# A change to a kernel

A Trainium2 kernel in raw Bass. Each change is traced through the code before it is run; then its result is given, and at the end why.

## The reference

~~~python
import numpy as np
import jax
import jax.numpy as jnp
def _softmax(x, axis=-1):
    return jax.nn.softmax(x, axis=axis)
def _gelu(x):
    return jax.nn.gelu(x, approximate=True)
def _silu(x):
    return jax.nn.silu(x)
def _sigmoid(x):
    return jax.nn.sigmoid(x)
def _layernorm(x, axis=-1, eps=1e-05):
    m = jnp.mean(x, axis=axis, keepdims=True)
    v = jnp.var(x, axis=axis, keepdims=True)
    return (x - m) / jnp.sqrt(v + eps)
def _scatter_add(tgt, idx, src, axis=0):
    return tgt.at[idx].add(src)
def _segment_sum(src, seg, n):
    return jax.ops.segment_sum(src, seg, n)
kernel_name = 'mk_seq_postln_d1_jaxref_r8_f42381'
def setup_inputs(seed: int=0):
    np.random.seed(seed)
    _w = jnp.asarray
    def _L0_attn_setup():
        import jax, jax.numpy as jnp
        import numpy as np
        HIDDEN = 512
        NUM_HEADS = 32
        HEAD_DIM = HIDDEN // NUM_HEADS
        def _fp8_roundtrip(x):
            return x.astype(jnp.float8_e4m3fn).astype(jnp.float32)
        key = jax.random.key(seed)
        ks = jax.random.split(key, 10)
        B, S = (2, 512)
        hidden_states = jax.random.normal(ks[0], (B, S, HIDDEN), dtype=jnp.float32)
        scale = 0.02
        def lin(kw, kb):
            w = jax.random.normal(kw, (HIDDEN, HIDDEN), dtype=jnp.float32) * scale
            b = jax.random.normal(kb, (HIDDEN,), dtype=jnp.float32) * scale
            return (w, b)
        wq, bq = lin(ks[1], ks[2])
        wk, bk = lin(ks[3], ks[4])
        wv, bv = lin(ks[5], ks[6])
        wl, bl = lin(ks[7], ks[8])
        wq, bq = (_fp8_roundtrip(wq), _fp8_roundtrip(bq))
        wk, bk = (_fp8_roundtrip(wk), _fp8_roundtrip(bk))
        wv, bv = (_fp8_roundtrip(wv), _fp8_roundtrip(bv))
        return {'hidden_states': hidden_states, 'wq': wq, 'bq': bq, 'wk': wk, 'bk': bk, 'wv': wv, 'bv': bv, 'wl': wl, 'bl': bl}
    _L0_attn_in = _L0_attn_setup()
    def _L0_ffn_setup():
        import jax, jax.numpy as jnp
        import numpy as np
        NF4_CODE = jnp.array([-1.0, -0.6961928009986877, -0.5250730514526367, -0.39491748809814453, -0.28444138169288635, -0.18477343022823334, -0.09105003625154495, 0.0, 0.07958029955625534, 0.16093020141124725, 0.24611230194568634, 0.33791524171829224, 0.44070982933044434, 0.5626170039176941, 0.7229568362236023, 1.0], dtype=jnp.float32)
        BLOCKSIZE = 64
        def nf4_quant_dequant(w):
            shape = w.shape
            flat = w.reshape(-1, BLOCKSIZE)
            absmax = jnp.max(jnp.abs(flat), axis=1, keepdims=True)
            normalized = flat / jnp.where(absmax == 0, 1.0, absmax)
            bounds = (NF4_CODE[:-1] + NF4_CODE[1:]) * 0.5
            idx = jnp.searchsorted(bounds, normalized)
            return (NF4_CODE[idx] * absmax).reshape(shape)
        key = jax.random.key(seed)
        k1, k2, k3, kx = jax.random.split(key, 4)
        D, H = (512, 1376)
        scale = 0.02
        w1 = jax.random.normal(k1, (H, D), jnp.float32) * scale
        w2 = jax.random.normal(k2, (H, D), jnp.float32) * scale
        w3 = jax.random.normal(k3, (D, H), jnp.float32) * scale
        x = jax.random.normal(kx, (2, 256, D), jnp.float32)
        return {'x': x, 'w1': w1, 'w2': w2, 'w3': w3}
    _L0_ffn_in = _L0_ffn_setup()
    _d = {'L0_attn_hidden_states': _L0_attn_in['hidden_states'], 'L0_attn_wq': _L0_attn_in['wq'], 'L0_attn_bq': _L0_attn_in['bq'], 'L0_attn_wk': _L0_attn_in['wk'], 'L0_attn_bk': _L0_attn_in['bk'], 'L0_attn_wv': _L0_attn_in['wv'], 'L0_attn_bv': _L0_attn_in['bv'], 'L0_attn_wl': _L0_attn_in['wl'], 'L0_attn_bl': _L0_attn_in['bl'], 'L0_ffn_w1': _L0_ffn_in['w1'], 'L0_ffn_w2': _L0_ffn_in['w2'], 'L0_ffn_w3': _L0_ffn_in['w3']}
    _x0 = _d['L0_attn_hidden_states']
    _d['L0_attn_hidden_states'] = jax.random.normal(jax.random.fold_in(jax.random.key(seed), 1), (4, 512, 512), dtype=_x0.dtype)
    del _x0
    return _d
def reference(L0_attn_hidden_states, L0_attn_wq, L0_attn_bq, L0_attn_wk, L0_attn_bk, L0_attn_wv, L0_attn_bv, L0_attn_wl, L0_attn_bl, L0_ffn_w1, L0_ffn_w2, L0_ffn_w3):
    def _L0_attn_ref(hidden_states, wq, bq, wk, bk, wv, bv, wl, bl):
        import jax, jax.numpy as jnp
        import numpy as np
        HIDDEN = 512
        NUM_HEADS = 32
        HEAD_DIM = HIDDEN // NUM_HEADS
        def _fp8_roundtrip(x):
            return x.astype(jnp.float8_e4m3fn).astype(jnp.float32)
        B, S, E = hidden_states.shape
        H, D = (NUM_HEADS, HEAD_DIM)
        q = (hidden_states @ wq.T + bq).reshape(B, S, H, D)
        k = (hidden_states @ wk.T + bk).reshape(B, S, H, D)
        v = (hidden_states @ wv.T + bv).reshape(B, S, H, D)
        latent = hidden_states @ wl.T + bl
        scores = jnp.einsum('bshd,bstd->bsht', q, k) / np.sqrt(D).astype(np.float32)
        probs = jax.nn.softmax(scores, axis=-1)
        context = jnp.einsum('bsht,bstd->bshd', probs, v).reshape(B, S, E)
        return context
    def _L0_ffn_ref(x, w1, w2, w3):
        import jax, jax.numpy as jnp
        import numpy as np
        NF4_CODE = jnp.array([-1.0, -0.6961928009986877, -0.5250730514526367, -0.39491748809814453, -0.28444138169288635, -0.18477343022823334, -0.09105003625154495, 0.0, 0.07958029955625534, 0.16093020141124725, 0.24611230194568634, 0.33791524171829224, 0.44070982933044434, 0.5626170039176941, 0.7229568362236023, 1.0], dtype=jnp.float32)
        BLOCKSIZE = 64
        def nf4_quant_dequant(w):
            shape = w.shape
            flat = w.reshape(-1, BLOCKSIZE)
            absmax = jnp.max(jnp.abs(flat), axis=1, keepdims=True)
            normalized = flat / jnp.where(absmax == 0, 1.0, absmax)
            bounds = (NF4_CODE[:-1] + NF4_CODE[1:]) * 0.5
            idx = jnp.searchsorted(bounds, normalized)
            return (NF4_CODE[idx] * absmax).reshape(shape)
        dq1 = nf4_quant_dequant(w1)
        dq2 = nf4_quant_dequant(w2)
        dq3 = nf4_quant_dequant(w3)
        gate = jnp.einsum('bsd,hd->bsh', x, dq1)
        up = jnp.einsum('bsd,hd->bsh', x, dq2)
        h = jax.nn.silu(gate) * up
        return jnp.einsum('bsh,dh->bsd', h, dq3)
    x = L0_attn_hidden_states
    x = _layernorm(x + _L0_attn_ref(x, L0_attn_wq, L0_attn_bq, L0_attn_wk, L0_attn_bk, L0_attn_wv, L0_attn_bv, L0_attn_wl, L0_attn_bl), axis=-1)
    x = _layernorm(x + _L0_ffn_ref(x, L0_ffn_w1, L0_ffn_w2, L0_ffn_w3), axis=-1)
    return x
_drawn_inputs = setup_inputs
def setup_inputs(seed=0):
    import zlib
    import numpy as np
    out = dict(_drawn_inputs(seed))
    spreads = {}
    factors = {'L0_attn_wq': 3.195,
     'L0_attn_bq': 8.0,
     'L0_attn_wk': 2.993,
     'L0_attn_bk': 8.0,
     'L0_attn_bv': 8.0}
    for name, (base, spread) in spreads.items():
        noise = np.random.default_rng([zlib.crc32(name.encode()), seed]).standard_normal(out[name].shape)
        drawn = base * np.exp(spread * noise) if base else spread * noise
        out[name] = jnp.asarray(drawn.astype(out[name].dtype))
    for name, factor in factors.items():
        out[name] = (out[name] * factor).astype(out[name].dtype)
    return out
~~~

## The kernel

This version passes the check below. Parts that the changes do not touch are left out, as marked.

~~~python
from contextlib import ExitStack
import numpy as np
import concourse.bass as bass
from concourse import mybir
F32 = mybir.dt.float32
F32R = mybir.dt.float32r
BF16 = mybir.dt.bfloat16
ALU = mybir.AluOpType
ACT = mybir.ActivationFunctionType
AX = mybir.AxisListType
P = 128
NF4 = np.array([-1.0, -0.6961928009986877, -0.5250730514526367, -0.39491748809814453,
                -0.28444138169288635, -0.18477343022823334, -0.09105003625154495, 0.0,
                0.07958029955625534, 0.16093020141124725, 0.24611230194568634,
                0.33791524171829224, 0.44070982933044434, 0.5626170039176941,
                0.7229568362236023, 1.0], dtype=np.float32)
BOUNDS = (NF4[:-1] + NF4[1:]) * np.float32(0.5)
LEVELS = len(BOUNDS)
QBLOCK = 64
EPS = 1e-5
TINY = 1.2e-38
STEEP = float(2.0 ** 64)
def level_bound(i):
    b = BOUNDS[i]
    return float(b if NF4[i + 1] > 0 else np.nextafter(b, np.float32(2.0), dtype=np.float32))
def layer_kernel(nc, x, wq, bq, wk, bk, wv, bv, w1, w2, w3, out):
    B, S, E = x.shape
    T = B * S
    KC = E // P
    H, D = 32, 16
    HID = w1.shape[0]
    NJ = -(-HID // P)
    HLAST = HID - (NJ - 1) * P
    Q4 = 4
    BK, TB = 512, 256
    NBK, NHB = T // BK, T // TB
    TI, GI = TB // Q4, 16
    NG = TI // GI
    GG = NHB * NG
    DV = D + 1
    MV = Q4 * DV
    Q_RUNS = ((0, 3), (0, 2), (0, 1))
    K_RUNS = ((0, 3), (1, 2), (2, 1))
    KS = D * 6
    GROUPS = [range(0, 4), range(4, 8), range(8, NJ)]
    NJG = 4
    STEPS = [(g, b, j) for g in range(len(GROUPS)) for b in range(NBK) for j in GROUPS[g]]
    NS = len(STEPS)
    BLOCK_OF = [g * NBK + b for g, b, _ in STEPS]
    LAST_STEP = [max(s for s in range(NS) if BLOCK_OF[s] == n) for n in range(3 * NBK)]
    FIRST_STEP = [min(s for s in range(NS) if BLOCK_OF[s] == n) for n in range(3 * NBK)]
    def rows_of(j):
        return HLAST if j == NJ - 1 else P
    UNITS = []
    for g, js in enumerate(GROUPS):
        UNITS += [("w", g, j) for j in js] + [("t", g, t) for t in range(2)]
    NU = len(UNITS)
    NU0 = len(GROUPS[0]) + 2
    def valid(g):
        return min(HID, P * (GROUPS[g][-1] + 1)) - P * GROUPS[g][0]
    def even_width(g):
        return -(-valid(g) // QBLOCK) * QBLOCK
    def odd_width(g):
        return -(-(valid(g) + QBLOCK // 2) // QBLOCK) * QBLOCK
    def width(u):
        kind, g, _ = UNITS[u]
        return 2 * E if kind == "w" else even_width(g) + odd_width(g)
    def parts_of(u):
        kind, _, j = UNITS[u]
        return rows_of(j) if kind == "w" else P
    WMAX = max(width(u) for u in range(NU))
    NBMAX = WMAX // QBLOCK
    NY = 3
    xf = x.rearrange("b s e -> (b s) e")
    of = out.rearrange("b s e -> (b s) e")
    w3_pairs = w3.rearrange("(r two) h -> r (two h)", two=2)
    qk_d = nc.dram_tensor("qk_parts", [2, NHB, 3 * E, TB], BF16, kind="Internal").ap()
    v_d = nc.dram_tensor("v_blocks", [NHB, E, TB], F32, kind="Internal").ap()
    x1_d = nc.dram_tensor("x1_parts", [NBK, P, 2, KC, BK], F32, kind="Internal").ap()
    LV_P = [1, 1, 1, 1, 1, 1, 1, 1, 1, 2, 1, 2] * NBK
    LV_P[:4] = [0] * 4
    LV_A = [2] * GG
    LV_F = [(2, 2)] * (8 * NJG) + [(0, 0)] * (NS - 8 * NJG)
    LV_F[:2] = [(0, 2)] * 2
    LV_F[2] = (0, 4)
    LV_F[4:20] = [(2, 3)] * 16
    TURNS = [("w", 0, c) for c in range(KC)] + [("x", 0, c) for c in range(KC)]
    for b in range(NBK):
        if b == 0:
            TURNS += [("w", 1, c) for c in range(KC)] + [("w", 2, c) for c in range(KC)]
        if b + 1 < NBK:
            TURNS += [("x", b + 1, c) for c in range(KC)]
    HEADS = [range(0, 7), range(7, 14), range(14, 21), range(21, 28), range(28, 32)]
    CT_AT = {8 * b + 10: b for b in range(NBK - 1)}
    XT_AT = {8 * b + 13 + k: [("xt", b, 2 * k), ("xt", b, 2 * k + 1)] for b in range(NBK - 1) for k in range(2)}
    for G in range(GG):
        if G in CT_AT:
            TURNS += [("ct", CT_AT[G], k) for k in range(len(HEADS))]
        TURNS += XT_AT.get(G, [])
    TAIL_1 = [("f", 0, s) for s in range(2)]
    TAIL_2 = [("f", u, s) for u in range(1, 3) for s in range(2)]
    TAIL_3 = [("f", u, s) for u in range(3, NU0) for s in range(2)]
    TURNS += TAIL_1 + TAIL_2 + [("ct", NBK - 1, k) for k in range(len(HEADS))] + TAIL_3
    F_TURNS = {0: [("xt", NBK - 1, 0), ("xt", NBK - 1, 1)], 1: [("xt", NBK - 1, 2), ("xt", NBK - 1, 3)]}
# ... lines 105 to 123 left out
    TURN = {key: n for n, key in enumerate(TURNS)}
    HIGH = {key: n for n, key in enumerate(k for k in TURNS if k[0] != "ct")}
    with ExitStack() as both, ExitStack() as proj, ExitStack() as att:
        def sb(name, shape, dt, stack=both):
            return stack.enter_context(nc.sbuf_tensor(name, shape, dt))
        def sem(name):
            return both.enter_context(nc.semaphore(name))
        def bank(name, n):
            return both.enter_context(nc.psum_tensor(name, [P, n, 512], F32))
        ident = sb("ident", [P, P], F32)
        bias = sb("bias", [P, 3, KC], F32)
        bound_b = sb("bound_b", [P, LEVELS], F32)
        half_neg = sb("half_neg", [P, Q4], F32)
        st6 = sb("st6", [P, Q4, 6], F32)
        mv = sb("mv", [P, Q4, 2], F32)
        ve = sb("ve", [P, Q4], F32)
        rstd = sb("rstd", [P, Q4], F32)
        nmr = sb("nmr", [P, Q4], F32)
        crec = sb("crec", [P, 2, 7 * Q4], F32)
        smax = sb("smax", [P, 2, GI], F32)
        nf_max = sb("nf_max", [P, 2, NBMAX], F32)
        nf_den = sb("nf_den", [P, NBMAX], F32)
        nf_rec = sb("nf_rec", [P, NBMAX], F32)
        part = sb("part", [P, T // P, E], F32)
        nf_w = sb("nf_w", [P, 2, WMAX], F32)
        nf_acc = sb("nf_acc", [P, 2, WMAX], F32)
        nf_y = sb("nf_y", [P, NY, WMAX], F32)
        w_hl = [sb(f"w_hl{i}", [P, 2, KC, E], F32R, proj) for i in range(3)]
        x_hl = [sb(f"x_hl{i}", [P, 2, KC, BK], F32R, proj) for i in range(2)]
        qk_p = sb("qk_p", [P, 3, 3, BK], BF16, proj)
        qk_r = sb("qk_r", [P, 3, BK], F32, proj)
        v_t = sb("v_t", [P, 2, BK], F32, proj)
        gap = sb("gap", [P, 256], F32, proj)
        wst = sb("wst", [P, 2, KC, E], F32, proj)
        gap2 = sb("gap2", [P, 256], F32, proj)
        dq0 = sb("dq0", [P, 2 * E * len(GROUPS[0]) + 2 * (even_width(0) + odd_width(0))], F32, proj)
        proj.close()
        st_0 = [sb(n, [KS, H, TB], BF16, att) for n in ("q_st0", "k_st0")]
        st_1 = [sb(n, [KS, H, TB], BF16, att) for n in ("q_st1", "k_st1")]
        stacks = (st_0, st_1)
        ctx = sb("ctx", [MV, H, P], F32, att)
        prob = sb("prob", [P, 2, GI, H], F32, att)
        probT = sb("probT", [P, 2, GI, H], F32, att)
        y_tmp = sb("y_tmp", [P, 2, 7 * Q4 * D], F32, att)
        gap3 = sb("gap3", [P, 128], F32, att)
        x1_st = sb("x1_st", [P, 2, 2, BK], F32R, att)
        v_bd = sb("v_bd", [P, MV, TI], F32, att)
        att.close()
        f1_a = [sb(n, [P, 2, KC, NJG * P], F32R) for n in ("f1_ha", "f1_la")]
        f3_a = [sb(n, [P, NJG, E], F32R) for n in ("f3_ha", "f3_la")]
        x1_hl = [sb(f"x1_hl{i}", [P, 2, KC, BK], F32R) for i in range(2)]
        hid_hl = sb("hid_hl", [P, 2, 2, BK], F32R)
        silu = sb("silu", [P, 2, BK], F32)
        f1_b = [sb(n, [P, 2, KC, NJG * P], F32R) for n in ("f1_hb", "f1_lb")]
        f3_b = [sb(n, [P, NJG, E], F32R) for n in ("f3_hb", "f3_lb")]
        f1, f3 = (f1_a, f1_b), (f3_a, f3_b)
        ps_t = bank("ps_t", 2)
        ps_s = bank("ps_s", 2)
        ps_p = bank("ps_p", 4)
        s_ident = sem("s_ident")
        s_const = sem("s_const")
        s_vzero = sem("s_vzero")
        s_x = [sem(f"s_xin{b}") for b in range(NBK)]
        s_w = [sem(f"s_win{i}") for i in range(3)]
        s_bias = sem("s_bias")
        s_tr = sem("s_tr")
        s_th = sem("s_th")
        s_tl = sem("s_tl")
        s_proj = sem("s_proj")
        s_qh = sem("s_qh")
        s_qr = sem("s_qr")
        s_qm = sem("s_qm")
        s_ql = sem("s_ql")
        s_vev = sem("s_vev")
        s_stq = [sem(f"s_stq{i}") for i in range(3)]
        s_stv = [sem(f"s_stv{i}") for i in range(2)]
        s_ldq = [sem(f"s_ldq{i}") for i in range(2)]
        s_ldk = [sem(f"s_ldk{i}") for i in range(2)]
        s_ldv = sem("s_ldv")
        s_score = sem("s_score")
        s_smax = sem("s_smax")
        s_ssub = sem("s_ssub")
        s_exp = sem("s_exp")
        s_probT = sem("s_probT")
        s_pv = sem("s_pv")
        s_ctx = sem("s_ctx")
        s_crec = sem("s_crec")
        s_y = sem("s_y")
        s_bn = sem("s_bn")
        s_mv = sem("s_mv")
# ... lines 214 to 243 left out
        def wait(eng, s, value):
            if value > 0:
                eng.wait_ge(s, value)
        def of_slot(n, slot, slots):
            return (n - slot + slots - 1) // slots
        def parts_stored(eng, tiles):
            for r in range(3):
                wait(eng, s_stq[r], 32 * of_slot(tiles, r, 3))
        def values_stored(eng, tiles):
            for r in range(2):
                wait(eng, s_stv[r], 16 * of_slot(tiles, r, 2))
        def x1_stored(eng, b):
            for r in range(2):
                eng.wait_ge(s_stx[r], 16 * 2 * (b + 1))
        def slot_of(i, part):
            return part if i == 0 else 2 - part
        def psum_free(eng, tau):
            b, k = divmod(tau, 3 * KC)
            if k < 2 * KC:
                eng.wait_ge(s_qr, 2 * KC * b + k + 1)
            else:
                eng.wait_ge(s_vev, KC * b + k - 2 * KC + 1)
        def down_over(eng, step):
            n = BLOCK_OF[step]
            if step == LAST_STEP[n]:
                eng.wait_ge(s_sum, Q4 * (n + 1))
            else:
                eng.wait_ge(s_down, step + 1 - n)
        def blocks(t):
            return t.rearrange("p (b k) -> p b k", k=QBLOCK)
        def dequantised(u):
            kind, g, k = UNITS[u]
            if u >= NU0:
                return nf_acc[0:parts_of(u), u % 2, 0:width(u)]
            at = 2 * E * k if kind == "w" else 2 * E * len(GROUPS[0]) + width(u) * k
            return dq0[:, at:at + width(u)]
        def turn_bank(key):
            return ps_t[:, TURN[key] % 2]
        def turn_shape(key):
# ... lines 283 to 291 left out
            src = src.rearrange("h (j r p) -> h j r p", j=2, r=2)[0:rows, 0:n]
            dst = [t[0:rows, 2 * s:2 * s + n, TB * k:TB * k + TB].rearrange("h j (p r) -> h j r p", r=2)
                   for t in f3[g % 2]]
            if n == 1:
                src, dst = src[:, 0], [d[:, 0] for d in dst]
            return src, dst
        def cols(b, e=None):
            return slice(Q4 * b, Q4 * b + Q4)
        block = both.enter_context(nc.Block())
        @block.sync
        def _(sp):
            loaded = [0]
            def load_x(b):
                for e in range(2):
                    sp.dma_start(part[TI * e:TI * e + TI, cols(b)],
                                 xf[BK * b + TB * e:BK * b + TB * e + TB, :].rearrange("(q i) f -> i q f", q=Q4)
                                 ).then_inc(s_x[b], 16)
            def load_w(i):
                if i == 2:
                    sp.wait_ge(s_tr, TURN[("w", 0, KC - 1)] + 1)
                w = (wq, wk, wv)[i].rearrange("(h m q) e -> q h m e", m=KC, q=Q4)
                for q in range(Q4):
                    sp.dma_start(wst[32 * q:32 * q + 32, i % 2], w[q]).then_inc(s_w[i], 16)
# ... lines 315 to 331 left out
            def levels(n, state=[0]):
                state[0] += n
                while loaded[0] < NU and state[0] >= LEVELS * (loaded[0] - 1):
                    load_unit()
            def load_stack(i, hb):
                stack, runs, s_ld = stacks[hb % 2][i], (Q_RUNS, K_RUNS)[i], (s_ldq, s_ldk)[i][hb % 2]
                row = 0
                for first, n in runs:
                    sp.dma_start(stack[row:row + D * n].rearrange("r h t -> r (h t)"),
                                 qk_d[i, hb, first * E:(first + n) * E].rearrange("(r h) t -> r (h t)", h=H)
                                 ).then_inc(s_ld, 16)
                    row += D * n
            def load_v(hb):
                for q in range(Q4):
                    sp.dma_start(v_bd[32 * q:32 * q + 32, DV * q:DV * q + D],
                                 v_d[hb].rearrange("(d t) s -> t d s", d=D)[:, :, TI * q:TI * q + TI]
                                 ).then_inc(s_ldv, 16)
            load_x(0)
            load_w(0)
            load_unit()
            load_w(1)
            for i, v in enumerate((bq, bk, bv)):
                for q in range(Q4):
                    sp.dma_start(bias[32 * q:32 * q + 32, i, :], v.rearrange("(h m q) -> q h m", m=KC, q=Q4)[q],
                                 allow_slow_non_contiguous=True).then_inc(s_bias, 16)
            load_unit()
            load_w(2)
            for b in range(1, NBK):
                load_x(b)
            for tau in range(3 * KC * NBK + 1):
                b, k = divmod(tau - 1, 3 * KC)
                if tau and k < 2 * KC:
                    i, m = divmod(k, KC)
                    n = 2 * KC * b + k
                    sp.wait_ge(s_ql, n + 1)
                    for e in range(2):
                        sp.dma_start(qk_d[i, 2 * b + e].rearrange("(a f) t -> f a t", a=3)[P * m:P * m + P],
                                     qk_p[:, n % 3, :, TB * e:TB * e + TB]).then_inc(s_stq[n % 3], 16)
                elif tau:
                    m = k - 2 * KC
                    n = KC * b + m
                    sp.wait_ge(s_vev, n + 1)
                    sp.dma_start(v_d[2 * b:2 * b + 2, P * m:P * m + P].rearrange("e f t -> f e t"),
                                 v_t[:, n % 2].rearrange("p (e t) -> p e t", e=2)).then_inc(s_stv[n % 2], 16)
                if tau < len(LV_P):
                    levels(LV_P[tau])
                if tau == 3 * KC * NBK - 4:
                    sp.wait_ge(s_proj, tau)
                    parts_stored(sp, 2 * KC)
                    load_stack(0, 0)
                    load_stack(1, 0)
            values_stored(sp, KC)
            sp.wait_ge(s_vzero, 1 + Q4)
            load_v(0)
            sp.wait_ge(s_proj, 3 * KC * NBK)
            load_stack(0, 1)
            load_stack(1, 1)
            for G in range(GG):
                hb, g = divmod(G, NG)
                levels(LV_A[G])
                if g == 1 and hb:
                    sp.wait_ge(s_pv, NG * hb)
                    values_stored(sp, KC * (hb // 2 + 1))
                    load_v(hb)
                if g == 3 and hb + 2 < NHB:
                    sp.wait_ge(s_score, NG * hb + NG)
                    parts_stored(sp, 2 * KC * ((hb + 2) // 2 + 1))
                    load_stack(0, hb + 2)
                    load_stack(1, hb + 2)
                for key in XT_AT.get(G, []):
                    _, b, c = key
                    sp.wait_ge(s_tl, TURN[key] + 1)
                    sp.dma_start(x1_d[b, :, :, c], x1_st[:, c % 2].bitcast(F32)).then_inc(s_stx[c % 2], 16)
            def load_x1(n):
                if n == 0:
                    sp.wait_ge(s_score, GG)
                elif n == 1:
                    sp.wait_ge(s_tr, TURN[("ct", NBK - 1, len(HEADS) - 1)] + 1)
                else:
                    sp.wait_ge(s_up, LAST_STEP[n - 2] + 1)
                x1_stored(sp, n % NBK)
                sp.dma_start(x1_hl[n % 2][:].bitcast(F32), x1_d[n % NBK]).then_inc(s_ldx[n % 2], 16)
            def store_out(b, q):
                sp.wait_ge(s_o, Q4 * b + q + 1)
                for e in range(2):
                    t0 = BK * b + TB * e + TI * q
                    sp.dma_start(of[t0:t0 + TI, :], part[TI * e:TI * e + TI, Q4 * b + q]).then_inc(s_out, 16)
            load_x1(0)
            load_x1(1)
            for s in range(NS):
                g, b, j = STEPS[s]
                levels(sum(LV_F[s]))
                for key in F_TURNS.get(s, []):
                    if key[0] == "xt":
                        _, bb, c = key
                        sp.wait_ge(s_tl, TURN[key] + 1)
                        sp.dma_start(x1_d[bb, :, :, c], x1_st[:, c % 2].bitcast(F32)).then_inc(s_stx[c % 2], 16)
                n = BLOCK_OF[s]
                if s == LAST_STEP[n] and n + 2 < 3 * NBK:
                    load_x1(n + 2)
                if g == 2 and b and s == FIRST_STEP[n] + 1:
                    for q in range(Q4):
                        store_out(b - 1, q)
            for q in range(Q4):
                store_out(NBK - 1, q)
            sp.wait_ge(s_out, 16 * 2 * Q4 * NBK)
        @block.gpsimd
        def _(pool):
            pool.memset(ident[:], 0.0).then_inc(s_ident, 1)
            pool.wait_ge(s_ident, 1)
            pool.affine_select(out=ident[:], in_=ident[:], compare_op=ALU.not_equal, fill=1.0, base=0,
                               pattern=[[-1, P]], channel_multiplier=1).then_inc(s_ident, 1)
            for i in range(LEVELS):
                pool.memset(bound_b[:, i:i + 1], -level_bound(i) * STEEP).then_inc(s_const, 1)
            pool.memset(half_neg[:], -0.5).then_inc(s_const, 1)
            pool.wait_ge(s_tr, TURN[("w", 2, KC - 1)] + 1)
            pool.memset(v_bd[:], 0.0).then_inc(s_vzero, 1)
            pool.wait_ge(s_vzero, 1)
            for q in range(Q4):
                pool.memset(v_bd[32 * q:32 * q + 32, DV * q + D], 1.0).then_inc(s_vzero, 1)
            for b in range(NBK):
                pool.wait_ge(s_ve, b + 1)
                pool.wait_ge(s_const, LEVELS + 1)
                pool.tensor_tensor(rstd[:], ve[:], half_neg[:], ALU.pow).then_inc(s_rstd, 1)
            for n in range(Q4 * NBK):
                q = n % Q4
                pool.wait_ge(s_ve2, n + 1)
                wait(pool, s_o, n - Q4 + 1)
                pool.tensor_tensor(rstd[:, q:q + 1], ve[:, q:q + 1], half_neg[:, 0:1], ALU.pow).then_inc(s_rstd2, 1)
        @block.scalar
        def _(act):
            level = [0]
            def steep(n):
                for at in range(level[0], min(level[0] + n, LEVELS * NU)):
                    u, i = divmod(at, LEVELS)
                    p, w = parts_of(u), width(u)
                    if i == 0:
                        act.wait_ge(s_nnorm, u + 1)
                    wait(act, s_nacc, at - NY + 1)
                    act.activation(nf_y[0:p, at % NY, 0:w], nf_w[0:p, u % 2, 0:w], ACT.Identity,
                                   bias=bound_b[0:p, i:i + 1], scale=STEEP).then_inc(s_ny, 1)
                level[0] = min(level[0] + n, LEVELS * NU)
            def high(key):
                act.wait_ge(s_tr, TURN[key] + 1)
                kind, k, c = key
                if kind == "w":
                    dst, src = w_hl[k][:, 0, c], turn_bank(key)
                elif kind == "x":
                    if k >= 2:
                        act.wait_ge(s_proj, 3 * KC * (k - 1))
                    dst, src = x_hl[k % 2][:, 0, c], turn_bank(key)
                elif kind == "xt":
                    wait(act, s_stx[c % 2], 16 * (2 * k + c // 2))
                    dst, src = x1_st[:, c % 2, 0], turn_bank(key)
                else:
                    src, dst = turn_shape(key)
                    dst = dst[0]
                    g = UNITS[k][1]
                    if g == 0:
                        act.wait_ge(s_score, GG)
                    elif g == 1:
                        x1_stored(act, NBK - 1)
                    else:
                        down_over(act, NBK * NJG - 1)
                act.activation(dst, src, ACT.Copy).then_inc(s_th, 1)
            def part_high(n):
                b, k = divmod(n, 2 * KC)
                i, m = divmod(k, KC)
                tau = 3 * KC * b + k
                act.wait_ge(s_proj, tau + 1)
                wait(act, s_stq[n % 3], 32 * (n // 3))
                act.activation(qk_p[:, n % 3, slot_of(i, 0)], ps_p[:, tau % 3], ACT.Identity,
                               bias=bias[:, i, m:m + 1]).then_inc(s_qh, 1)
            def part_middle(n):
                i = n % (2 * KC) // KC
                act.wait_ge(s_qr, n + 1)
                act.activation(qk_p[:, n % 3, slot_of(i, 1)], qk_r[:, n % 3], ACT.Copy).then_inc(s_qm, 1)
            def value(n):
                b, m = divmod(n, KC)
                tau = 3 * KC * b + 2 * KC + m
                act.wait_ge(s_proj, tau + 1)
                wait(act, s_stv[n % 2], 16 * (n // 2))
                act.activation(v_t[:, n % 2], ps_p[:, tau % 3], ACT.Identity, bias=bias[:, 2, m:m + 1]
                               ).then_inc(s_vev, 1)
            def exp(G):
                act.wait_ge(s_ssub, G + 1)
                act.activation(prob[:, G % 2], prob[:, G % 2], ACT.Exp, scale=1.0 / float(np.sqrt(np.float32(D)))
                               ).then_inc(s_exp, 1)
            def context(G):
                hb, g = divmod(G, NG)
                b, e = divmod(hb, 2)
                act.wait_ge(s_pv, G + 1)
                if e == 0 and g == 0 and b:
                    act.wait_ge(s_tr, TURN[("ct", b - 1, len(HEADS) - 1)] + 1)
                at = TI * e + GI * g
                act.activation(ctx[:, :, at:at + GI],
                               ps_p[0:MV, (3, 0)[G % 2]].rearrange("p (i h) -> p h i", h=H), ACT.Copy
                               ).then_inc(s_ctx, 1)
            def norm_1(b):
                act.wait_ge(s_nmr, b + 1)
                for q in range(Q4):
                    t = part[:, Q4 * b + q]
                    act.activation(t, t, ACT.Identity, bias=nmr[:, q:q + 1], scale=rstd[:, q:q + 1]
                                   ).then_inc(s_x1, 1)
            def norm_2(b, q):
                act.wait_ge(s_nmr2, Q4 * b + q + 1)
                t = part[:, Q4 * b + q]
                act.activation(t, t, ACT.Identity, bias=nmr[:, q:q + 1], scale=rstd[:, q:q + 1]).then_inc(s_o, 1)
            act.wait_ge(s_const, LEVELS + 1)
            for c in range(KC):
# ... lines 542 to 544 left out
            act.wait_ge(s_bias, 16 * 3 * Q4)
            for tau in range(3 * KC * NBK):
                b, k = divmod(tau, 3 * KC)
                i, m = divmod(k, KC)
                if b == 0 and i < 2:
# ... lines 550 to 557 left out
                else:
                    if m == 0:
                        part_middle(2 * KC * b + 2 * KC - 1)
                    value(KC * b + m)
                steep(LV_P[tau])
            for G in range(GG):
                if G >= 3:
# ... lines 565 to 580 left out
            for s in range(NS):
# ... lines 582 to 590 left out
                if s >= 2:
                    down_over(act, s - 2)
                act.activation(hid_hl[0:rows, s % 2, 0], silu[0:rows, s % 2], ACT.Copy).then_inc(s_hh, 1)
                for key in F_TURNS.get(s, []):
                    high(key)
# ... lines 596 to 602 left out
        def _(pe):
            def three(dst, wh, wl, rh, rl, start, stop):
                pe.matmul(dst, wh, rh, start=start, stop=False)
                pe.matmul(dst, wh, rl, start=False, stop=False)
                return pe.matmul(dst, wl, rh, start=False, stop=stop)
            def turn(key):
# ... lines 609 to 629 left out
                else:
# ... lines 631 to 639 left out
                    else:
                        for a, j in enumerate(GROUPS[g][2 * s:2 * s + 2]):
                            for r, first in enumerate((0, even_width(g) + QBLOCK // 2)):
                                first += P * (2 * s + a)
                                t = pe.transpose(dst[0:rows_of(j), TB * a + P * r:TB * a + P * r + P],
                                                 src[:, first:first + rows_of(j)], ident[:])
                t.then_inc(s_tr, 1)
            def project(tau):
                b, k = divmod(tau, 3 * KC)
                i, m = divmod(k, KC)
                if tau >= 3:
                    psum_free(pe, tau - 3)
                if k == 0:
                    pe.wait_ge(s_th, HIGH[("x", b, KC - 1)] + 1)
# ... lines 654 to 658 left out
                for c in range(KC):
                    t = three(ps_p[:, tau % 3], w[:, 0, c, m * P:(m + 1) * P], w[:, 1, c, m * P:(m + 1) * P],
                              xx[:, 0, c], xx[:, 1, c], c == 0, c == KC - 1)
                t.then_inc(s_proj, 1)
            def scores(G):
                hb, g = divmod(G, NG)
# ... lines 665 to 675 left out
            def values(G):
                hb, g = divmod(G, NG)
                if G == 1:
                    pe.wait_ge(s_vev, KC * NBK)
                if g == 0:
                    pe.wait_ge(s_ldv, 16 * Q4 * (hb + 1))
                pe.wait_ge(s_probT, G + 1)
                wait(pe, s_ctx, G - 1)
                for i in range(GI):
                    t = pe.matmul(ps_p[0:MV, (3, 0)[G % 2], i * H:(i + 1) * H], v_bd[:, :, g * GI + i],
                                  probT[:, G % 2, i], start=True, stop=True)
                t.then_inc(s_pv, 1)
# ... lines 688 to 706 left out
            def down(s):
# ... lines 708 to 718 left out
                for q in range(Q4):
                    if s == FIRST_STEP[n]:
                        wait(pe, s_drain, Q4 * (n - 1) + q + 1)
                    hh, hl = (hid_hl[0:rows, s % 2, a, q * P:(q + 1) * P] for a in range(2))
                    t = three(ps_p[:, q], hh, hl, fh, fl, s == FIRST_STEP[n], s == LAST_STEP[n])
                    if s == LAST_STEP[n]:
                        t.then_inc(s_sum, 1)
# ... lines 726 to 730 left out
            for c in range(KC):
                turn(("x", 0, c))
            for tau in range(3 * KC * NBK):
                b, k = divmod(tau, 3 * KC)
                i, m = divmod(k, KC)
                if b == 0 and i < 2:
                    turn(("w", i + 1, m))
                elif b + 1 < NBK and i == 2:
                    turn(("x", b + 1, m))
                project(tau)
            for G in range(GG):
                scores(G)
# ... lines 743 to 767 left out
        def _(dve):
            level = [0]
            def biggest(u):
                p, w = parts_of(u), width(u)
                dve.wait_ge(s_nld[u % 2], 32 * (u // 2 + 1))
                dve.tensor_reduce(nf_max[0:p, u % 2, 0:w // QBLOCK], blocks(nf_w[0:p, u % 2, 0:w]), AX.X, ALU.max,
                                  apply_absolute_value=True).then_inc(s_nmax, 1)
            def denominator(u):
                p, nb = parts_of(u), width(u) // QBLOCK
                dve.wait_ge(s_nmax, u + 1)
                dve.tensor_scalar(nf_den[0:p, 0:nb], nf_max[0:p, u % 2, 0:nb], TINY, None, ALU.max
                                  ).then_inc(s_nden, 1)
            def reciprocal(u):
                p, nb = parts_of(u), width(u) // QBLOCK
                dve.wait_ge(s_nden, u + 1)
                dve.reciprocal(nf_rec[0:p, 0:nb], nf_den[0:p, 0:nb]).then_inc(s_nrec, 1)
            def normalise(u):
                p, w = parts_of(u), width(u)
                dve.wait_ge(s_nrec, u + 1)
                v = blocks(nf_w[0:p, u % 2, 0:w])
                dve.tensor_tensor(v, v, nf_rec[0:p, 0:w // QBLOCK].unsqueeze(2).to_broadcast(
                    [p, w // QBLOCK, QBLOCK]), ALU.mult).then_inc(s_nnorm, 1)
            def scale(u):
                p, w = parts_of(u), width(u)
                dve.wait_ge(s_nacc, LEVELS * (u + 1))
                dve.tensor_tensor(blocks(dequantised(u)), blocks(nf_acc[0:p, u % 2, 0:w]),
                                  nf_max[0:p, u % 2, 0:w // QBLOCK].unsqueeze(2).to_broadcast(
                                      [p, w // QBLOCK, QBLOCK]), ALU.mult).then_inc(s_dq, 1)
            BEFORE = {9: biggest, 10: denominator, 11: reciprocal, 12: normalise}
# ... lines 797 to 807 left out
                    else:
                        dve.wait_ge(s_nacc, at)
                        dve.scalar_tensor_tensor(out=acc, in0=y, scalar=float(NF4[i + 1]), in1=acc,
                                                 op0=ALU.min, op1=ALU.max).then_inc(s_nacc, 1)
                    if i in BEFORE and u + 1 < NU:
                        BEFORE[i](u + 1)
                    if i == LEVELS - 1:
                        scale(u)
                level[0] = min(level[0] + n, LEVELS * NU)
            def low(key):
                dve.wait_ge(s_th, HIGH[key] + 1)
                kind, k, c = key
                src = turn_bank(key)
                if kind == "w":
                    hi, lo = w_hl[k][:, 0, c], w_hl[k][:, 1, c]
                elif kind == "x":
                    hi, lo = x_hl[k % 2][:, 0, c], x_hl[k % 2][:, 1, c]
                elif kind == "xt":
                    hi, lo = x1_st[:, c % 2, 0], x1_st[:, c % 2, 1]
                else:
                    src, (hi, lo) = turn_shape(key)
                dve.tensor_tensor(lo, src, hi.bitcast(F32), ALU.subtract).then_inc(s_tl, 1)
            def part_rest(n):
                b, k = divmod(n, 2 * KC)
                i, m = divmod(k, KC)
                dve.wait_ge(s_qh, n + 1)
                dve.scalar_tensor_tensor(out=qk_r[:, n % 3], in0=ps_p[:, (3 * KC * b + k) % 3],
                                         scalar=bias[:, i, m:m + 1], in1=qk_p[:, n % 3, slot_of(i, 0)],
                                         op0=ALU.add, op1=ALU.subtract).then_inc(s_qr, 1)
            def part_low(n):
                i = n % (2 * KC) // KC
                dve.wait_ge(s_qm, n + 1)
                dve.tensor_tensor(qk_p[:, n % 3, slot_of(i, 2)], qk_r[:, n % 3], qk_p[:, n % 3, slot_of(i, 1)],
                                  ALU.subtract).then_inc(s_ql, 1)
            def scores_of(G):
                return ps_s[:, G % 2].rearrange("p (i t) -> p i t", t=H)
            def highest(G):
                dve.wait_ge(s_score, G + 1)
                dve.tensor_reduce(smax[:, G % 2], scores_of(G), AX.X, ALU.max).then_inc(s_smax, 1)
            def shift(G):
                dve.wait_ge(s_smax, G + 1)
                dve.tensor_tensor(prob[:, G % 2], scores_of(G), smax[:, G % 2].unsqueeze(2).to_broadcast([P, GI, H]),
                                  ALU.subtract).then_inc(s_ssub, 1)
            def swap(G):
                dve.wait_ge(s_exp, G + 1)
                wait(dve, s_pv, G - 1)
                dve.transpose(probT[:, G % 2].rearrange("p i h -> p (i h)"),
                              prob[:, G % 2].rearrange("p i h -> p (i h)")).then_inc(s_probT, 1)
            def add_context(b):
                for k, hs in enumerate(HEADS):
                    key = ("ct", b, k)
                    n, h = len(HEADS) * b + k, len(hs)
                    dve.wait_ge(s_tr, TURN[key] + 1)
                    src = turn_bank(key)[:, 0:h * MV].rearrange("p (h q d) -> p h q d", q=Q4, d=DV)
                    rec = crec[:, k % 2, 0:h * Q4].rearrange("p (h q) -> p h q", q=Q4)
                    dve.reciprocal(rec, src[:, :, :, D]).then_inc(s_crec, 1)
                    dve.wait_ge(s_crec, n + 1)
                    tmp = y_tmp[:, k % 2, 0:h * Q4 * D].rearrange("p (h q d) -> p h q d", q=Q4, d=D)
                    dve.tensor_tensor(tmp, src[:, :, :, 0:D], rec.unsqueeze(3).to_broadcast([P, h, Q4, D]), ALU.mult
                                      ).then_inc(s_tl, 1)
                    dve.wait_ge(s_tl, TURN[key] + 1)
                    y = part[:, cols(b), D * hs[0]:D * (hs[-1] + 1)].rearrange("p q (h d) -> p h q d", d=D)
                    dve.tensor_tensor(y, y, tmp, ALU.add).then_inc(s_y, 1)
            def moments(b):
                dve.wait_ge(s_y, len(HEADS) * (b + 1))
                for q in range(Q4):
                    dve.bn_stats(st6[:, q], part[:, Q4 * b + q]).then_inc(s_bn, 1)
                for q in range(Q4):
                    dve.wait_ge(s_bn, Q4 * b + q + 1)
                    dve.bn_aggr(mv[:, q], st6[:, q]).then_inc(s_mv, 1)
                dve.wait_ge(s_mv, Q4 * (b + 1))
                dve.tensor_scalar(ve[:], mv[:, :, 1], EPS, None, ALU.add).then_inc(s_ve, 1)
            def mean_shift(b):
                dve.wait_ge(s_rstd, b + 1)
                dve.scalar_tensor_tensor(out=nmr[:], in0=mv[:, :, 0], scalar=-1.0, in1=rstd[:],
                                         op0=ALU.mult, op1=ALU.mult).then_inc(s_nmr, 1)
            for c in range(KC):
                low(("w", 0, c))
            for c in range(KC):
                low(("x", 0, c))
            for step in (biggest, denominator, reciprocal, normalise):
                step(0)
            dve.wait_ge(s_bias, 16 * 3 * Q4)
            for tau in range(3 * KC * NBK):
                b, k = divmod(tau, 3 * KC)
                i, m = divmod(k, KC)
                if b == 0 and i < 2:
# ... lines 895 to 902 left out
                elif m == 0:
                    part_low(2 * KC * b + 2 * KC - 1)
                lift(LV_P[tau])
            for G in range(GG):
                highest(G)
# ... lines 908 to 932 left out
            def drain(n):
                b = n % NBK
                for q in range(Q4):
                    dve.wait_ge(s_sum, Q4 * n + q + 1)
                    t = part[:, Q4 * b + q]
                    dve.tensor_tensor(t, ps_p[:, q], t, ALU.add).then_inc(s_drain, 1)
                    if n >= 2 * NBK:
                        a = Q4 * b + q + 1
# ... lines 941 to 970 left out
_INS = ["L0_attn_hidden_states", "L0_attn_wq", "L0_attn_bq", "L0_attn_wk", "L0_attn_bk", "L0_attn_wv",
        "L0_attn_bv", "L0_ffn_w1", "L0_ffn_w2", "L0_ffn_w3"]
def kernel(**inputs):
# ... lines 974 to 977 left out
    for name in _INS:
        a = np.ascontiguousarray(inputs[name])
        arrays[f"in_{name}"] = a
        args.append(nc.dram_tensor(f"in_{name}", a.shape, mybir.dt.from_np(a.dtype), kind="ExternalInput").ap())
    shape = inputs["L0_attn_hidden_states"].shape
    args.append(nc.dram_tensor("out_0", shape, F32, kind="ExternalOutput").ap())
# ... lines 984 to 987 left out
~~~

## The check

Each version is built for the chip and then run in the instruction-level simulator with its race detector on. The run must end, and the outputs must be finite and agree with the reference within bounds. A version can fail by a data race, a semaphore race, a deadlock, NaN or inf, wrong values, a read of memory that it has not written, or a refusal by the build. The simulator fills memory that was never written with NaN and refuses most reads of bytes that still belong to an earlier tile. The race detector takes semaphore waits and drains, with what follows from them, as order. Queue order serves between TensorE's matmuls and transposes, except in the row-tile case below; on another engine it does not order a compute instruction's write after an earlier compute instruction's read, whatever the distance. It also counts as data races, when nothing orders them, two engines on one PSUM bank and 32-partition quadrant, reads included; two matmuls from different row tiles of one tiling mode into one bank and quadrant; and two Pool instructions in which different Q7 cores both read or both write the same 16 partitions, the cores being counted from each operand's start partition. A wait on an engine's compute instruction covers its earlier compute instructions. Most reads of SBUF or PSUM bytes last written under another tensor's name are refused, padding included.

## Change 1, to the kernel above

~~~diff
--- before.py
+++ after.py
@@ -42,6 +42,7 @@
     Q_RUNS = ((0, 3), (0, 2), (0, 1))
     K_RUNS = ((0, 3), (1, 2), (2, 1))
     KS = D * 6
+    TS = TB + 16
     GROUPS = [range(0, 4), range(4, 8), range(8, NJ)]
     NJG = 4
     STEPS = [(g, b, j) for g in range(len(GROUPS)) for b in range(NBK) for j in GROUPS[g]]
@@ -74,7 +75,7 @@
     xf = x.rearrange("b s e -> (b s) e")
     of = out.rearrange("b s e -> (b s) e")
     w3_pairs = w3.rearrange("(r two) h -> r (two h)", two=2)
-    qk_d = nc.dram_tensor("qk_parts", [2, NHB, 3 * E, TB], BF16, kind="Internal").ap()
+    qk_d = nc.dram_tensor("qk_parts", [2, NHB, 3 * E, TS], BF16, kind="Internal").ap()
     v_d = nc.dram_tensor("v_blocks", [NHB, E, TB], F32, kind="Internal").ap()
     x1_d = nc.dram_tensor("x1_parts", [NBK, P, 2, KC, BK], F32, kind="Internal").ap()
     LV_P = [1, 1, 1, 1, 1, 1, 1, 1, 1, 2, 1, 2] * NBK
@@ -155,17 +156,16 @@
         v_t = sb("v_t", [P, 2, BK], F32, proj)
         gap = sb("gap", [P, 256], F32, proj)
         wst = sb("wst", [P, 2, KC, E], F32, proj)
-        gap2 = sb("gap2", [P, 256], F32, proj)
+        gap2 = sb("gap2", [P, 704], F32, proj)
         dq0 = sb("dq0", [P, 2 * E * len(GROUPS[0]) + 2 * (even_width(0) + odd_width(0))], F32, proj)
         proj.close()
-        st_0 = [sb(n, [KS, H, TB], BF16, att) for n in ("q_st0", "k_st0")]
-        st_1 = [sb(n, [KS, H, TB], BF16, att) for n in ("q_st1", "k_st1")]
+        st_0 = [sb(n, [KS, H, TS], BF16, att) for n in ("q_st0", "k_st0")]
+        st_1 = [sb(n, [KS, H, TS], BF16, att) for n in ("q_st1", "k_st1")]
         stacks = (st_0, st_1)
         ctx = sb("ctx", [MV, H, P], F32, att)
         prob = sb("prob", [P, 2, GI, H], F32, att)
         probT = sb("probT", [P, 2, GI, H], F32, att)
-        y_tmp = sb("y_tmp", [P, 2, 7 * Q4 * D], F32, att)
-        gap3 = sb("gap3", [P, 128], F32, att)
+        y_tmp = sb("y_tmp", [P, 7 * Q4 * D], F32, att)
         x1_st = sb("x1_st", [P, 2, 2, BK], F32R, att)
         v_bd = sb("v_bd", [P, MV, TI], F32, att)
         att.close()
@@ -365,7 +365,7 @@
                     n = 2 * KC * b + k
                     sp.wait_ge(s_ql, n + 1)
                     for e in range(2):
-                        sp.dma_start(qk_d[i, 2 * b + e].rearrange("(a f) t -> f a t", a=3)[P * m:P * m + P],
+                        sp.dma_start(qk_d[i, 2 * b + e].rearrange("(a f) t -> f a t", a=3)[P * m:P * m + P, :, 0:TB],
                                      qk_p[:, n % 3, :, TB * e:TB * e + TB]).then_inc(s_stq[n % 3], 16)
                 elif tau:
                     m = k - 2 * KC
@@ -862,7 +862,7 @@
                     rec = crec[:, k % 2, 0:h * Q4].rearrange("p (h q) -> p h q", q=Q4)
                     dve.reciprocal(rec, src[:, :, :, D]).then_inc(s_crec, 1)
                     dve.wait_ge(s_crec, n + 1)
-                    tmp = y_tmp[:, k % 2, 0:h * Q4 * D].rearrange("p (h q d) -> p h q d", q=Q4, d=D)
+                    tmp = y_tmp[:, 0:h * Q4 * D].rearrange("p (h q d) -> p h q d", q=Q4, d=D)
                     dve.tensor_tensor(tmp, src[:, :, :, 0:D], rec.unsqueeze(3).to_broadcast([P, h, Q4, D]), ALU.mult
                                       ).then_inc(s_tl, 1)
                     dve.wait_ge(s_tl, TURN[key] + 1)
~~~

### Trace

1. Hunks in order.
 - `TS = TB + 16` = 272 is a new constant.
 - `qk_d` rows grow from 256 to 272 bf16 columns.
 - `gap2` grows from 256 to 704 floats (+1792 B).
 - The four stacks grow from `[96, 32, 256]` to `[96, 32, 272]`, 16384 to 17408 B per partition each.
 - `y_tmp` loses its two-slot axis (3584 to 1792 B) and `gap3` (512 B) goes.
 - The q/k store writes columns `0:TB` only.
 - `add_context` uses one `y_tmp` slot. No semaphore or PSUM bank changes.

2. Sizes used below: T = 2048, KC = 4, NBK = 4, so 48 projections. Offsets are counted from the end of the `both` tensors allocated before `proj`. The `proj` stack holds `w_hl0` 0–16384, `w_hl1` 16384–32768, `w_hl2` 32768–49152, `x_hl0` 49152–65536, `x_hl1` 65536–81920, `qk_p` to 91136, `qk_r` to 97280, `v_t` to 101376, `gap` to 102400, `wst` to 118784, `gap2` to 121600 (was 119808) and `dq0` to 146688.

3. `proj.close()` returns this space and the `att` tensors are laid over it. Before: q_st0 0–16384, k_st0 16384–32768, q_st1 to 49152, k_st1 to 65536, matching `w_hl0`, `w_hl1`, `w_hl2`, `x_hl0` exactly. After: q_st0 0–17408, k_st0 17408–34816, q_st1 34816–52224, k_st1 52224–69632, ctx to 86016, prob to 90112, probT to 94208, y_tmp to 96000, x1_st to 104192, v_bd to 121600. The end of v_bd equals the new start of `dq0`, so the `gap2` growth keeps v_bd off the dequantised weights.

4. Does the space still fit? The earlier `both` tensors add up, in bytes: ident 512, bias 48, bound_b 60, half_neg 16, st6 96, mv 32, ve, rstd and nmr 48, crec 224, smax 128, nf_max 136, nf_den and nf_rec 136, part 32768, nf_w 8704, nf_acc 8704, nf_y 13056. That is 64668. With 146688 the total is 211356, against 212992 for the roughly 208 KiB that the Trainium skill's SBUF page gives as usable. Padding each small tensor to 32 B adds under 300 B. It fits.

5. Single `y_tmp`: does round k+1 overwrite `tmp` while round k's `dve.tensor_tensor(y, y, tmp, ALU.add)` still reads it? Queue order alone is not enough. Round k+1, however, issues `dve.reciprocal(...).then_inc(s_crec, 1)` after that add, then `dve.wait_ge(s_crec, n + 1)` before writing `tmp`. A wait on an engine's compute instruction covers its earlier compute instructions, so the add has finished. This holds for n = 0, 1, a middle round and across blocks. Closed by the `s_crec` wait.

6. Does the moved v_bd (104192–121600) meet `wst`? Its memset follows `pool.wait_ge(s_tr, TURN[("w", 2, KC - 1)] + 1)`, after the last weight transpose. `x1_st` now overlaps the first 1792 B of `wst`, but its first writer is an "xt" turn at G = 13, long after. Closed.

7. The loads of the stacks. `load_stack(0, 0)` and `load_stack(1, 0)` run at `if tau == 3 * KC * NBK - 4`, that is tau = 44, after `sp.wait_ge(s_proj, tau)`. `s_proj` >= 44 means that projections 0 to 43 are complete. Projections 44 to 47 remain: b = 3, k = 8 to 11, so i = 2, the value projections.

8. Which weights do 44 to 47 read? The line binding `w` in `project` is left out, but the printed turns write weight k into `w_hl[k]` and the printed matmul reads `w[:, 0, c, m * P:(m + 1) * P]` for every c. The value weights were turned into `w_hl[2]`, and three separate weight tensors have no other use.

9. The overlap: k_st0 ends at 34816, `w_hl2` starts at 32768. The first 2048 B of `w_hl2` are `[hi, c = 0, 0:512]`, all four m ranges. The K load writes them on partitions 0 to 95: stack bytes 15360 to 17408, heads 28 (last part) to 31.

10. Is anything ordering this DMA after the matmuls? Its waits are `s_proj >= 44` and `parts_stored(sp, 2 * KC)`, the latter about q/k stores of block 0. The wait for all projections, `sp.wait_ge(s_proj, 3 * KC * NBK)`, comes only before `load_stack(0, 1)`. The PE side has no printed wait on `s_ldk` before projection 44. A DMA writing bytes that four later projections read, with no order between them, is a race. The former layout ended k_st0 exactly at `w_hl2`'s start, which is why the early load was sound there.

11. The second early load: q_st0 0–17408 covers `w_hl0` and 1024 B of `w_hl1`. Both were last read by projections up to tau 43 (k up to 7 in block 3), which the wait covers. The st_1 loads follow `s_proj >= 48`, so x_hl and `w_hl2` are finished there.

12. The padded columns: who writes `qk_d[..., 256:272]`? The store writes `:, 0:TB` only, and `load_stack` reads the full rows `qk_d[i, hb, first * E:(first + n) * E]`, 272 columns. No printed line writes the 16 others, so each stack load copies never-written DRAM into the stack's pad. Whether scores reads the pad is left out. Whether the simulator stops a DMA copying such bytes is not settled by the printed lines; if it does, the stop comes at the q load, just before the K load.

13. ctx now covers `qk_p` bytes 81920–86016. Formerly prob lay there and was written earlier, at `shift`. A ctx write follows `s_pv`, hence `s_probT`, `s_exp` and `s_ssub`, so it comes after any order which that earlier write needed. hid_hl (81920–90112) now overlaps ctx; the deciding PE lines are left out.

14. Two faults stand. The K load over `w_hl2` is unordered against projections 44 to 47 on every schedule. The pad read is also certain, but its detection in a plain DMA copy is less sure. The forecast is a data race, with an unwritten read as the next likelihood.

Verdict before the run: it fails with a data race (chance of passing: 4 in 100).

### Result

The version produced NaN or inf.

~~~text
NonfiniteError: qk_parts has 24576 nan elements, 5.88235294117647%
~~~

## Trying a fix

Step 12 found it: `qk_parts` columns 256:272 are never written, and 1536 rows times 16 gives the 24576 NaN elements, 16/272 of the first q load. Both sides need `0:TB`. Steps 9 and 10 name a second fault, cured by moving the first K load.

~~~diff
--- before.py
+++ after.py
@@ -338,6 +338,6 @@
                 row = 0
                 for first, n in runs:
-                    sp.dma_start(stack[row:row + D * n].rearrange("r h t -> r (h t)"),
-                                 qk_d[i, hb, first * E:(first + n) * E].rearrange("(r h) t -> r (h t)", h=H)
+                    sp.dma_start(stack[row:row + D * n, :, 0:TB],
+                                 qk_d[i, hb, first * E:(first + n) * E, 0:TB].rearrange("(r h) t -> r h t", h=H)
                                  ).then_inc(s_ld, 16)
                     row += D * n
@@ -380,9 +380,9 @@
                     parts_stored(sp, 2 * KC)
                     load_stack(0, 0)
-                    load_stack(1, 0)
             values_stored(sp, KC)
             sp.wait_ge(s_vzero, 1 + Q4)
             load_v(0)
             sp.wait_ge(s_proj, 3 * KC * NBK)
+            load_stack(1, 0)
             load_stack(0, 1)
             load_stack(1, 1)
~~~

The loads now read only stored columns, and the K load over `w_hl2` follows all 48 projections, which need nothing from it, so no deadlock arises. Semaphore counts and space stay. The stack pads stay unwritten; a left-out score access that spans 272 columns would show it. The moved `prob` and `ctx` over `qk_p`, and `hid_hl` over `ctx`, rest on left-out waits. Passing is more likely than not. Chance of passing: 77 in 100.

The patched version passed the check.

The run passes: no load reads an unwritten column, and no race is reported. It does not test the move of `load_stack(1, 0)` alone, and the patched version was not run on a chip. The patch cures the unwritten read. It gives up loads of whole 272-column rows, so columns 256 to 271 of `qk_d` have no printed use left, and the K load no longer overlaps the last four projections.

## Why change 1 failed

The rule that decides the case comes from the check and the message: unwritten memory holds NaN, and a DMA that reads it as a source is refused, even before an engine uses the data. Before the change, rows of `qk_d` were `TB` wide, so the stores filled every column that `load_stack` read.

The overlap with `w_hl2`, which no run reported, falls under another rule: a DMA that writes bytes which earlier matmuls read must be ordered after those matmuls. Before the change, k_st0 ended where `w_hl2` began.

On a chip the copy would move stale DRAM bytes into the pad columns of the stacks. `scores` is partly left out, but the patched version passes with the same pads unwritten, and the check would have stopped a read of them. So the pad columns alone would change no result.

The trace in hindsight. Step 12 found the cause: "No printed line writes the 16 others". It then left open whether a DMA copying such bytes is stopped, and step 14 put the race first. The check's own text fills unwritten memory with NaN and lists NaN or inf and a read of unwritten memory among the failures, and step 12 itself placed the q load "just before the K load". That order should have ranked the unwritten read first and pointed to NaN.

The race of steps 7 to 10 is not shown by the failing run, which stopped earlier. By the printed code it looks real, but lines of `project` are left out, and no run had the `0:TB` loads with the early K load. The patched version still has the overlap of addresses but issues `load_stack(1, 0)` behind `sp.wait_ge(s_proj, 3 * KC * NBK)`, so it lacks the race.

To carry over. When a DRAM scratch row is padded, check that the stores write every column that the loads read; under this checker a plain DMA copy of the unwritten pad fails at the read, before any engine uses it.
